# Rescheduling the start and end of a fused attention and FFN kernel: split value-weight preparation, reordered early stores and late loads, and part of the softmax denominator sums moved to the Vector engine

A Trainium2 kernel in raw Bass, reviewed for correctness before it was run.

## The reference

~~~python
import numpy as np
import jax
import jax.numpy as jnp
def _softmax(x, axis=-1):
    return jax.nn.softmax(x, axis=axis)
def _gelu(x):
    return jax.nn.gelu(x, approximate=True)
def _silu(x):
    return jax.nn.silu(x)
def _sigmoid(x):
    return jax.nn.sigmoid(x)
def _layernorm(x, axis=-1, eps=1e-05):
    m = jnp.mean(x, axis=axis, keepdims=True)
    v = jnp.var(x, axis=axis, keepdims=True)
    return (x - m) / jnp.sqrt(v + eps)
def _scatter_add(tgt, idx, src, axis=0):
    return tgt.at[idx].add(src)
def _segment_sum(src, seg, n):
    return jax.ops.segment_sum(src, seg, n)
kernel_name = 'mk_seq_postln_d1_jaxref_r4_6f3937'
def setup_inputs(seed: int=0):
    np.random.seed(seed)
    _w = jnp.asarray
    def _L0_attn_setup():
        import jax, jax.numpy as jnp
        import numpy as np
        D_MODEL = 256
        N_HEADS = 16
        D_HIDDEN = 1024
        BATCH = 2
        N_CTX = 512
        def _split_heads(t, n_heads):
            B, S, D = t.shape
            return t.reshape(B, S, n_heads, D // n_heads).transpose(0, 2, 1, 3)
        key = jax.random.key(seed)
        ks = jax.random.split(key, 4)
        scale = 0.02
        x = jax.random.normal(ks[0], (BATCH, N_CTX, D_MODEL), dtype=jnp.float32)
        Wk = jax.random.normal(ks[1], (D_MODEL, D_MODEL), dtype=jnp.float32) * scale
        bk = jnp.zeros((D_MODEL,), dtype=jnp.float32)
        Wv = jax.random.normal(ks[2], (D_MODEL, D_HIDDEN), dtype=jnp.float32) * scale
        bv = jnp.zeros((D_HIDDEN,), dtype=jnp.float32)
        Wf = jax.random.normal(ks[3], (D_HIDDEN, D_MODEL), dtype=jnp.float32) * scale
        bf = jnp.zeros((D_MODEL,), dtype=jnp.float32)
        return {'x': x, 'Wk': Wk, 'bk': bk, 'Wv': Wv, 'bv': bv, 'Wf': Wf, 'bf': bf}
    _L0_attn_in = _L0_attn_setup()
    def _L0_ffn_setup():
        import jax, jax.numpy as jnp
        import numpy as np
        DIM = 256
        HIDDEN = 768
        SCALE = 1.0 / 127.0
        def _dequant(w_int, dtype):
            return w_int.astype(dtype) * jnp.asarray(SCALE, dtype)
        key = jax.random.key(seed)
        k_x, k_g, k_u, k_d = jax.random.split(key, 4)
        x = jax.random.normal(k_x, (4, 512, DIM), dtype=jnp.float32)
        w_gate = jax.random.randint(k_g, (HIDDEN, DIM), -127, 128, dtype=jnp.int32)
        w_up = jax.random.randint(k_u, (HIDDEN, DIM), -127, 128, dtype=jnp.int32)
        w_down = jax.random.randint(k_d, (DIM, HIDDEN), -127, 128, dtype=jnp.int32)
        return {'x': x, 'w_gate': w_gate, 'w_up': w_up, 'w_down': w_down}
    _L0_ffn_in = _L0_ffn_setup()
    _d = {'L0_attn_x': _L0_attn_in['x'], 'L0_attn_Wk': _L0_attn_in['Wk'], 'L0_attn_bk': _L0_attn_in['bk'], 'L0_attn_Wv': _L0_attn_in['Wv'], 'L0_attn_bv': _L0_attn_in['bv'], 'L0_attn_Wf': _L0_attn_in['Wf'], 'L0_attn_bf': _L0_attn_in['bf'], 'L0_ffn_w_gate': _L0_ffn_in['w_gate'], 'L0_ffn_w_up': _L0_ffn_in['w_up'], 'L0_ffn_w_down': _L0_ffn_in['w_down']}
    _x0 = _d['L0_attn_x']
    _d['L0_attn_x'] = jax.random.normal(jax.random.fold_in(jax.random.key(seed), 1), (8, 1024, 256), dtype=_x0.dtype)
    del _x0
    return _d
def reference(L0_attn_x, L0_attn_Wk, L0_attn_bk, L0_attn_Wv, L0_attn_bv, L0_attn_Wf, L0_attn_bf, L0_ffn_w_gate, L0_ffn_w_up, L0_ffn_w_down):
    def _L0_attn_ref(x, Wk, bk, Wv, bv, Wf, bf):
        import jax, jax.numpy as jnp
        import numpy as np
        D_MODEL = 256
        N_HEADS = 16
        D_HIDDEN = 1024
        BATCH = 2
        N_CTX = 512
        def _split_heads(t, n_heads):
            B, S, D = t.shape
            return t.reshape(B, S, n_heads, D // n_heads).transpose(0, 2, 1, 3)
        B, S, D = x.shape
        H = N_HEADS
        Q = _split_heads(x, H)
        K = _split_heads(x @ Wk + bk, H)
        V = _split_heads(x @ Wv + bv, H)
        causal = jnp.tril(jnp.ones((S, S), dtype=bool))
        mask = jnp.where(causal, 0.0, -jnp.inf).astype(x.dtype)
        scores = jnp.einsum('bhqd,bhkd->bhqk', Q, K) + mask
        attn = jax.nn.softmax(scores, axis=-1)
        o = jnp.einsum('bhqk,bhkd->bhqd', attn, V)
        o = o.transpose(0, 2, 1, 3).reshape(B, S, -1)
        return x + jax.nn.gelu(o, approximate=False) @ Wf + bf
    def _L0_ffn_ref(x, w_gate, w_up, w_down):
        import jax, jax.numpy as jnp
        import numpy as np
        DIM = 256
        HIDDEN = 768
        SCALE = 1.0 / 127.0
        def _dequant(w_int, dtype):
            return w_int.astype(dtype) * jnp.asarray(SCALE, dtype)
        wg = _dequant(w_gate, x.dtype)
        wu = _dequant(w_up, x.dtype)
        wd = _dequant(w_down, x.dtype)
        gate = jnp.einsum('bsd,hd->bsh', x, wg)
        up = jnp.einsum('bsd,hd->bsh', x, wu)
        h = jax.nn.silu(gate) * up
        return jnp.einsum('bsh,dh->bsd', h, wd)
    x = L0_attn_x
    x = _layernorm(x + _L0_attn_ref(x, L0_attn_Wk, L0_attn_bk, L0_attn_Wv, L0_attn_bv, L0_attn_Wf, L0_attn_bf), axis=-1)
    x = _layernorm(x + _L0_ffn_ref(x, L0_ffn_w_gate, L0_ffn_w_up, L0_ffn_w_down), axis=-1)
    return x
_drawn_inputs = setup_inputs
def setup_inputs(seed=0):
    import zlib
    import numpy as np
    out = dict(_drawn_inputs(seed))
    spreads = {'L0_attn_bk': (0.0, 0.8), 'L0_attn_bv': (0.0, 0.372), 'L0_attn_bf': (0.0, 0.1)}
    factors = {'L0_attn_Wk': 5.078, 'L0_attn_Wv': 4.415}
    for name, (base, spread) in spreads.items():
        noise = np.random.default_rng([zlib.crc32(name.encode()), seed]).standard_normal(out[name].shape)
        drawn = base * np.exp(spread * noise) if base else spread * noise
        out[name] = jnp.asarray(drawn.astype(out[name].dtype))
    for name, factor in factors.items():
        out[name] = (out[name] * factor).astype(out[name].dtype)
    return out
~~~

## The kernel before

This version passed the check below.

Parts that the change does not touch are left out, as marked.

~~~python
from contextlib import ExitStack
import concourse.bass as bass
from concourse import mybir
F32 = mybir.dt.float32
F32R = mybir.dt.float32r
BF16 = mybir.dt.bfloat16
F16 = mybir.dt.float16
I32 = mybir.dt.int32
ALU = mybir.AluOpType
ACT = mybir.ActivationFunctionType
AX = mybir.AxisListType
P = 128
BANK = 512
MASKED = -1.0e30
EPS = 1.0e-5
HSCALE = 0.125
SQ = 32
LN_EXP = "natural_log_exp_and_others"
QSCALE = 1.0 / 127.0
HSTEP = 64
SROWS = 48
SHROWS = 2
GT = tuple((0, u) for u in range(4)) + tuple((1, u) for u in range(8))
T_USES = ((0,), (3, 1), (2, 10), (4,), (5,), (6,), (7,), (8,), (11, 9))
S_USES = (((0, 0), (2, 0)), ((4, 0),), ((5, 0),), ((1, 0), (5, 1)), ((6, 0),), ((7, 0),), ((3, 0),), ((4, 1), (6, 1)), ((7, 1),))
S_ORDER = tuple(g for use in S_USES for g in use)
NU = 9
NS = 12
NBURST = 6
RINGP = 3
LEAD = 2
PV_ORDER = (0, 1, 2, 3, 4, 5, 6, 10, 7, 8, 9, 11)
PV_AT = (2, 2, 3, 3, 4, 4, 5, 5, 6, 7, 7, 7)
O0_AT = 4
O1_AT = 8
DEN_AT = 9
DEN_COPY_AT = 10
ALONE = 2
JOB_AT = (4, 5, 6)
EARLY_AT = (0, 1, 2, 3, 7, 8, 9, 10)
EARLY_BANK = (0, 1, 0, 1, 1, 0, 1, 0)
EARLY_WAIT = (-1, 0, 1, 2, 4, 4, 5, 6)
YSCALE = 2048.0
# ... lines 44 to 55 left out
def build(nc, xT, x, Wk, bk, Wv, bv, Wf, bf, wg, wu, wd, out):
    B, D, S = xT.shape
    HV = Wv.shape[1]
    FH = wg.shape[1]
    DH = 16
    H = D // DH
    DV = HV // H
    DC = D // P
    HC = HV // P
    FC = FH // P
    NT = S // P
    PAIRS = B * H // 2
    U = BANK
    UT = U // P
    UNITS = B * S // U
    HPC = P // DH
    assert DH * 8 == P and DV * 2 == P and S == 2 * U and 3 * DH == SROWS and UT == 4
    qd = nc.dram_tensor("q_rows", (3, B, H, DH, S), F32, kind="Internal").ap()
    kd = nc.dram_tensor("k_rows", (3, B, H, DH, S), F32, kind="Internal").ap()
    vd = nc.dram_tensor("v_pairs", (PAIRS, NT, P, P), F32, kind="Internal").ap()
    od = nc.dram_tensor("o_heads", (B, HV, S), F32, kind="Internal").ap()
    sd = nc.dram_tensor("shifts", (PAIRS, 2, SHROWS, S), F32, kind="Internal").ap()
    dd = nc.dram_tensor("denominators", (PAIRS, 2, 2, BANK), F32, kind="Internal").ap()
    rd = nc.dram_tensor("reciprocals", (B, H, S), F32, kind="Internal").ap()
    with ExitStack() as ctx:
        def sb(name, shape, dt, c=ctx):
            return c.enter_context(nc.sbuf_tensor(name, shape, dt))
        def sem(name):
            return ctx.enter_context(nc.semaphore(name))
# ... lines 85 to 115 left out
        RING = 4
        qctx = ExitStack()
        Q = [sb(f"q_stack{i}", [HSTEP + SROWS + SHROWS, S], F32R, qctx) for i in range(RING)]
        qctx.close()
        dn = [dn0, sb("den_wide1", [P, HC, U], F32)]
        K = [sb(f"k_stack{i}", [HSTEP + SROWS + SHROWS, S], F32R) for i in range(RING)]
        V = [sb(f"v_pair{i}", [P, NT, P], F32) for i in range(RING)]
# ... lines 123 to 143 left out
        W = [sb(f"weights{i}", [P, 2, BANK], F32, abctx) for i in range(NU)]
# ... lines 145 to 174 left out
        rg = [ctx.enter_context(nc.psum_tensor(f"ring{i}", [P, 2, BANK], F32)) for i in range(RINGP)]
        oo = [ctx.enter_context(nc.psum_tensor(f"o_acc{i}", [P, BANK], F32)) for i in range(2)]
# ... lines 177 to 258 left out
        JOBS = [("k", c, 0) for c in range(DC)] + [("v", i, hf) for i in range(UT) for hf in range(2)]
        NVB = len(v_banks)
        NJ = len(JOBS)
        NV = NJ - DC
        SHARE = (range(0, 3), range(3, 5), range(5, 8), range(8, 10))
        GROUPS = PAIRS // 4
# ... lines 265 to 289 left out
        MASKED_USES = tuple(i for i, use in enumerate(T_USES) if is_diag(use[0]))
        NM = len(MASKED_USES)
        def masked(t):
            return MASKED_USES.index(use_of(t)) + 1
        def max_count(j):
# ... lines 295 to 297 left out
        ADDS = (1, 2, 3, 10, 7, 8, 9, 11)
        NA = len(ADDS)
        def added(t):
            return ADDS.index(t) + 1
        STEPS_B = PAIRS + 5
        LOOP_B = (STEPS_B, 12, 4, UNITS - ALONE - 4)
        STEPS_C = UNITS + 1
        LOOP_C = (STEPS_C, 3, 2, (UNITS - 6) // 2)
# ... lines 306 to 308 left out
        def _(sp):
            def load_early_x(a):
                sp.dma_start((xt, xt_e)[a][:], xT[a // 2:a // 2 + 1, :, a % 2 * U:a % 2 * U + U].rearrange(
                    "o (c p) t -> (o p) c t", p=P)).then_inc(s_xe[a], 16)
            def store_half(rows, parts, stored, a, c):
                for m, split in enumerate(parts):
                    sp.dma_start(rows.rearrange("m b h d t -> m b (h d) t")[m, a // 2, P * c:P * (c + 1),
                                                                           a % 2 * U:a % 2 * U + U],
                                 split[:, c].bitcast(F32)).then_inc(stored, 16)
            def store_early(a, c):
                hi, lo = ((x_hi, x_lo), (xe_hi, xe_lo))[a]
                sp.wait_ge(s_xes, a + 1)
                store_half(qd, (hi, hi, lo), s_qst if c else s_row0, a, c)
            def store_early_k(a, c):
                hi, lo = ((k_hi, k_lo), (ke_hi, ke_lo))[a]
                sp.wait_ge(s_eks, DC * a + c + 1)
                store_half(kd, (hi, lo, hi), s_kst if c else s_row0, a, c)
            def store_early_v(a, i):
                sp.wait_ge(s_eev, NV * a + 2 * (i + 1))
                put_v(a, i)
            def load_x(a, first=False):
# ... lines 330 to 334 left out
                sp.dma_start(xt[:], xT[bass.ds(a // 2, 1), :, bass.ds(a % 2 * U, U)].rearrange(
                    "o (c p) t -> (o p) c t", p=P)).then_inc(s_xt, 16)
            def store_rows(rows, parts, stored, a):
                for m, split in enumerate(parts):
                    sp.dma_start(rows.rearrange("m b h d t -> m b (h d) t")[m, bass.ds(a // 2, 1), :,
                                                                           bass.ds(a % 2 * U, U)].rearrange(
                        "o (c p) t -> (o p) c t", p=P), split[:].bitcast(F32)).then_inc(stored, 16)
            def store_q(a):
                sp.wait_ge(s_xs, a + 1 - ALONE)
# ... lines 344 to 355 left out
                    "h o t v -> (o t) h v"), vs[:, i].rearrange("t (h v) -> t h v", v=P)
                    ).then_inc(s_vst[i], 16)
            def load_stacks(r, it):
                n = r + RING * it
                slot = r % RING
                if r == 0:
                    sp.wait_ge(s_row0, 16 * 6 * ALONE)
                elif r % 4 == 0:
                    for stored in (s_qst, s_kst):
                        sp.wait_ge(stored, 16 * 3 * (min(r // 4 + 2, UNITS) + it))
                        settle(sp, s_passed["sp"])
                if r >= RING:
                    sp.wait_ge(s_st, NU * (n - RING + 1))
                    settle(sp, s_passed["sp"])
                for stack, rows in ((Q, qd), (K, kd)):
                    for h in range(2):
                        sp.dma_start(stack[slot][HSTEP * h:HSTEP * h + SROWS, :].bitcast(F32),
                                     rows.rearrange("m b h d t -> m (b h) d t")[:, bass.ds(2 * n + h, 1)].rearrange(
                                         "m o d t -> (o d) m t")).then_inc(s_stack[slot], 16)
            def load_v(r, it):
                n = r + RING * it
                slot = r % RING
                if r % 4 == 0:
                    for stored in s_vst:
                        sp.wait_ge(stored, 16 * (min(r // 4 + 2, UNITS) + it))
                        settle(sp, s_passed["sp"])
                if r >= RING:
# ... lines 383 to 409 left out
            def load_den(i):
                for stored in s_dst:
                    sp.wait_ge(stored, 16 * 2 * (i + 1))
                    settle(sp, s_passed["sp"])
                sp.dma_start(den_c[:], dd[bass.ds(4 * i, 4)].rearrange("n h c (p f) -> (n h c p) f", f=8 * S // P)
# ... lines 415 to 420 left out
            def attend(r, it):
# ... lines 422 to 436 left out
                if r == 0:
                    for i in range(2):
                        store_early_v(1, i)
                if r == 1:
                    for i in range(2, UT):
                        store_early_v(1, i)
                    load_v(0, 0)
                    load_v(1, 0)
                if a is not None:
                    if k == 1:
                        store_k(a)
                    if k == 2:
                        store_v(a, 0)
                        if r // 4 + ALONE + 1 < UNITS:
                            load_x(a + 1)
                    if k == 3:
                        store_v(a, 1)
                if r % 4 == 3 and 7 <= r < 4 * GROUPS + 7:
                    load_den((r - 7) // 4 + it)
# ... lines 456 to 462 left out
                if r == 4:
                    sp.dma_start(wf_sb[:], Wf.rearrange("(c p) n -> p c n", p=P)).then_inc(s_w_in, 16)
                if r == PAIRS - 6:
                    sp.wait_ge(s_job, NJ * (UNITS - ALONE))
                    sp.wait_ge(s_xs, UNITS - ALONE)
                    sp.wait_ge(s_qst, 16 * 3 * UNITS)
                    sp.wait_ge(s_kst, 16 * 3 * UNITS)
                    for stored in s_vst:
                        sp.wait_ge(stored, 16 * UNITS)
                    for i in range(2):
                        sp.wait_ge(s_ost[i], 16 * (PAIRS // B // 2))
                    sp.wait_ge(s_rst, 16 * 2)
                    load_rest()
                    load_g(0, 0)
                if r == PAIRS - 4:
                    load_dn(0, 0)
                if r == PAIRS + 1:
                    sp.wait_ge(s_wrest, 3)
                    load_g(1, 0)
            def load_g(r, it):
                b, t0 = unit_of(r, it)
                n = r + 2 * it
                if r >= 2:
                    sp.wait_ge(s_wf, UT * (n - 1))
# ... lines 487 to 493 left out
            def load_dn(r, it):
                b, t0 = unit_of(r, it)
                n = r + 2 * it
                if r >= 2:
                    sp.wait_ge(s_gn, HC * (n - 1))
                    settle(sp, s_passed["sp"])
                for h in range(2):
                    sp.dma_start(dn[r % 2][DV * h:DV * (h + 1)], rd[bass.ds(b, 1), h:H:2, t0:t0 + U].rearrange(
                        "o c t -> (o c) t").partition_broadcast(DV)).then_inc(s_dn[r % 2], 16)
            def load_rest():
                sp.dma_start(wi_in[0][:].rearrange("p (c n) -> p c n", c=DC),
                             wg.rearrange("(c p) n -> p c n", p=P)).then_inc(s_w_in, 16)
                sp.dma_start(wi_in[1][:].rearrange("p (c n) -> p c n", c=DC),
                             wu.rearrange("(c p) n -> p c n", p=P)).then_inc(s_w_in, 16)
                sp.dma_start(wi_in[2][:].rearrange("p (c n) -> p c n", c=FC),
                             wd.rearrange("(c p) n -> p c n", p=P)).then_inc(s_w_in, 16)
            load_early_x(0)
            sp.dma_start(wk_in[:], Wk.rearrange("(c p) n -> p c n", p=P)).then_inc(s_wk_in, 16)
            load_early_x(1)
            sp.dma_start(wv_in[:], Wv.rearrange("(c p) n -> p c n", p=P)).then_inc(s_wv_in, 16)
            sp.dma_start(bk_sb[:], bk).then_inc(s_bk, 16)
            sp.dma_start(bv_sb[:], bv).then_inc(s_w_in, 16)
            sp.dma_start(bf_sb[:], bf.partition_broadcast(P)).then_inc(s_w_in, 16)
            store_early(0, 0)
            store_early(0, 1)
            store_early(1, 0)
            store_early_k(0, 0)
            store_early_k(1, 0)
            store_early(1, 1)
            sp.wait_ge(s_krows, 2 * RING)
            load_stacks(0, 0)
            for a in range(ALONE):
                store_early_k(a, 1)
            load_x(ALONE, True)
            for i in range(UT):
                store_early_v(0, i)
            walk(sp, *LOOP_B, attend)
            for i in range(2):
                sp.wait_ge(s_ost[i], 16 * PAIRS // 2)
            for i in range(2):
                sp.wait_ge(s_dst[i], 16 * PAIRS // 2)
            def finish(r, it):
                n = r + 2 * it
                if r + 2 < UNITS:
                    load_dn(r + 2, it)
# ... lines 539 to 550 left out
            for i in range(2):
                sp.wait_ge(s_out[i], 16 * UNITS // 2)
        @block.gpsimd
        def _(pool):
            pool.memset(ident32[:], 0.0).then_inc(s_blank, 1)
            pool.memset(causal[:], 0.0).then_inc(s_blank, 1)
            pool.wait_ge(s_blank, 2)
            pool.affine_select(out=ident32[:], in_=ident32[:], compare_op=ALU.not_equal, fill=1.0, base=0,
                               pattern=[[-1, P]], channel_multiplier=1).then_inc(s_const, 1)
            last = causal[:, BANK - P:BANK]
            pool.affine_select(out=last, in_=last, compare_op=ALU.is_ge, fill=MASKED, base=0,
                               pattern=[[-1, P]], channel_multiplier=1).then_inc(s_const, 1)
            pool.wait_ge(s_wvhi, 1)
            pool.tensor_tensor(wv_lo[:], wv_in[:], wv_hi[:].bitcast(F32), ALU.subtract).then_inc(s_wvs, 1)
            pool.wait_ge(s_const, 4)
            pool.wait_ge(s_wvs, 1)
            for i in range(RING):
                for h in range(2):
                    if i + h:
                        pool.wait_ge(s_krows, 2 * i + h)
                    low = HSTEP * h + SQ
                    pool.memset(K[i][low:HSTEP * h + SROWS + SHROWS, :].bitcast(F32), -1.0).then_inc(s_krows, 1)
            def mask(i, rt, n):
                pool.wait_ge(s_w, NU * n + i + 1)
                settle(pool, s_passed["pool"])
                if i == 0:
                    if rt >= 2:
                        pool.wait_ge(s_den, n - 1)
                        settle(pool, s_passed["pool"])
                    pool.affine_select(out=acc0[rt % 2][:, :, 0:P], in_=W[0][:, :, 0:P], compare_op=ALU.is_ge, fill=0.0,
                                       base=0, pattern=[[0, 2], [1, P]], channel_multiplier=-1)
                if len(T_USES[i]) == 1:
# ... lines 583 to 588 left out
                pool.affine_select(out=diag, in_=diag, compare_op=ALU.is_ge, fill=0.0, base=0,
                                   pattern=pattern, channel_multiplier=-1).then_inc(s_sel, 1)
            def split_shifts(r, n):
                pool.wait_ge(s_max, NS * (n + 1))
# ... lines 593 to 599 left out
                pool.tensor_tensor(shift_parts[:, :, 1], rowmax[r % 2][:], shift_parts[:, :, 0].bitcast(F32),
                                   ALU.subtract).then_inc(s_shp, 1)
            def x_low(a):
                pool.wait_ge(s_xhi, a + 1 - ALONE)
                settle(pool, s_passed["pool"])
                pool.tensor_tensor(x_lo[:], xt[:], x_hi[:].bitcast(F32), ALU.subtract).then_inc(s_xs, 1)
            def add(t, rt, n):
                c, u = GT[t]
                w = width_of(t)
                acc = (acc0 if c == 0 else acc1)[rt % 2]
                dst = acc[:, :, BANK - w:BANK]
                if is_diag(t):
                    pool.wait_ge(s_sel, NM * n + masked(t))
                else:
                    pool.wait_ge(s_w, NU * n + use_of(t) + 1)
                if t == 10:
                    pool.wait_ge(s_add1, 2 * (n + 1))
                elif t != 1:
                    pool.wait_ge(s_add, NA * n + added(t) - 1)
                other = W[0][:, :, BANK - w:BANK] if t == 1 else dst
                pool.tensor_tensor(dst, other, weights(t), ALU.add).then_inc(s_add, 1)
            def attend(r, it):
                n = r + RING * it
                if 1 <= r <= PAIRS:
                    split_shifts(r - 1, n - 1)
                now, m = LEAD <= r < PAIRS + LEAD, (r - LEAD, n - LEAD)
                if now:
                    mask(0, *m)
                    mask(1, *m)
                if LEAD < r <= PAIRS + LEAD:
                    add(11, r - LEAD - 1, n - LEAD - 1)
                if now:
                    mask(2, *m)
                    add(1, *m)
                    add(2, *m)
                    add(3, *m)
                if r % 4 == 0 and unit_beside(r, it) is not None:
                    x_low(unit_beside(r, it))
                if now:
                    add(10, *m)
                    add(7, *m)
                    mask(7, *m)
                    add(8, *m)
                    mask(8, *m)
                    add(9, *m)
            walk(pool, *LOOP_B, attend)
            def finish(r, it):
                if r >= 1:
                    m = r - 1 + 2 * it
                    for f in range(FC):
                        pool.wait_ge(s_hh, FC * m + f + 1)
                        pool.tensor_tensor(h_lo[:, f], h32[f % 2][:], h_hi[:, f],
                                           ALU.subtract).then_inc(s_hl, 1)
            walk(pool, *LOOP_C, finish)
        @block.tensor
        def _(pe):
# ... lines 656 to 668 left out
                                 (x_lo[:, c, toks], wv_hi[:, c, cols]))
                    for k, (l, m) in enumerate(terms):
                        e = mm(bank, l, m, 3 * c + k == 0, 3 * c + k == last)
                e.then_inc(ready, 1)
            pe.wait_ge(s_wks, 1)
            for a in range(ALONE):
                pe.wait_ge(s_xes, a + 1)
                for j in range(DC):
                    job(j, k_banks[DC * a + j], *((x_hi, x_lo), (xe_hi, xe_lo))[a], s_ej)
            pe.wait_ge(s_wvs, 1)
            for v in range(NV):
                if v >= NVB:
                    pe.wait_ge(s_eev, v - NVB + 1)
                job(DC + v, v_banks[v % NVB], x_hi, x_lo, s_ej)
            pe.wait_ge(s_eks, DC * ALONE)
            pe.wait_ge(s_eev, NV - 2)
            pe.wait_ge(s_const, 4)
            pe.wait_ge(s_krows, 2 * RING)
            def job_beside(r, it, b):
                found = job_at(r, it, b)
                if found is None:
# ... lines 690 to 701 left out
                if b in JOB_AT[:2] and r >= LEAD:
                    pe.wait_ge(s_oev, 2 * (r - LEAD + RING * it) + 1)
                job(i, oo[0][:], x_hi, x_lo, s_job)
            def score(j, r, n, it):
# ... lines 706 to 708 left out
                if r >= LEAD and NU * (r - LEAD) + j > 0:
                    pe.wait_ge(s_w, NU * (n - LEAD) + j)
                elif j >= 2:
                    pe.wait_ge(s_max, NS * n + max_count(j - 2))
# ... lines 713 to 722 left out
                e.then_inc(s_sc, 1)
            def scoreT(i, rt, n, it):
                q, k = Q[rt % RING], K[rt % RING]
                if i == 0:
                    pe.wait_ge(s_shl[rt % RING], 16 * 2 * (rt // RING + it + 1))
                if rt + LEAD < PAIRS and i >= 2:
                    pe.wait_ge(s_max, NS * (n + LEAD) + max_count(i - 2))
                elif rt + LEAD <= PAIRS and i < 2:
                    pe.wait_ge(s_max, NS * (n + LEAD - 1) + max_count(NU + i - 2))
                else:
                    pe.wait_ge(s_w, NU * n + i - 2)
# ... lines 734 to 740 left out
            def weigh(t, r, rp, n, it):
# ... lines 742 to 752 left out
                if is_diag(t):
                    pe.wait_ge(s_sel, NM * n + masked(t))
                for h in range(2):
                    e = mm(oo[c][DV * h:DV * (h + 1), BANK - width_of(t):BANK],
                           V[rp % RING][:, u, DV * h:DV * (h + 1)], weights(t)[:, h], u == 0, u == 4 * c + 3)
                e.then_inc(s_pv, 1)
            def denominators(rn, n):
                pe.wait_ge(s_oev, 2 * (n + 1))
                pe.wait_ge(s_add, NA * (n + 1))
                for h in range(2):
                    for c in range(2):
# ... lines 764 to 817 left out
            def gate_up(r, m):
# ... lines 819 to 822 left out
                for f in range(FC):
                    if r > 0 or f >= 2:
                        pe.wait_ge(s_h, FC * m + f - 1)
                    cols = slice(P * f, P * (f + 1))
                    for ps, w in ((gate_ps[f % 2], wg_sb), (up_ps[f % 2], wu_sb)):
# ... lines 828 to 831 left out
            def down(m):
                for i in range(UT):
                    for f in range(FC):
                        if i == 0:
                            pe.wait_ge(s_hl, FC * m + f + 1)
                        for k, part_ in enumerate((h_hi, h_lo)):
                            e = mm(dn_ps[:, D * i:D * (i + 1)], part_[:, f, P * i:P * (i + 1)], wd_sb[:, f],
# ... lines 839 to 858 left out
        def _(act):
            def copy(o, i):
                return nc.scalar.activation(o, i, ACT.Copy)
            act.preload_act_table_set(LN_EXP)
            def copy_v(j, a, bank):
                what, i, hf = JOBS[j]
                act.wait_ge(s_job, NJ * (a - ALONE) + j + 1)
                if hf == 0:
                    act.wait_ge(s_vst[i], 16 * a)
                copy(vs[:, i, BANK * hf:BANK * (hf + 1)], bank).then_inc(s_ev, 1)
            def x_high(a, first):
                act.wait_ge(s_xt, 16 * (a + 1 - ALONE))
# ... lines 871 to 876 left out
                act.wait_ge(s_qst, 16 * 3 * a)
                copy(x_hi[:], xt[:]).then_inc(s_xhi, 1)
            def k_high(c, a, bank):
                act.wait_ge(s_job, NJ * (a - ALONE) + c + 1)
                act.wait_ge(s_kst, 16 * 3 * a)
                nc.scalar.activation(k_hi[:, c], bank, ACT.Identity, bias=bk_sb[:, c:c + 1]).then_inc(s_khi, 1)
            def copy_early_v(a, v, bank):
                what, i, hf = JOBS[DC + v]
                act.wait_ge(s_ej, DC * ALONE + NV * a + v + 1)
                if a and hf == 0:
                    act.wait_ge(s_vst[i], 16 * a)
                copy(vs[:, i, BANK * hf:BANK * (hf + 1)], bank).then_inc(s_eev, 1)
            act.wait_ge(s_wv_in, 16)
            copy(wv_hi[:], wv_in[:]).then_inc(s_wvhi, 1)
            for v in range(NV):
                copy_early_v(0, v, v_banks[v % NVB])
            act.wait_ge(s_wks, 1)
            act.wait_ge(s_wvs, 1)
            act.wait_ge(s_const, 4)
            def exponent(i, rt, n):
                act.wait_ge(s_st, NU * n + i + 1)
                if rt >= 1:
                    act.wait_ge(s_pv, NS * (n - 1) + max(PV_ORDER.index(t) for t in T_USES[i]) + 1)
                    if i in (3, 4, 5):
                        act.wait_ge(s_add1, 2 * (n - 1) + (1 if i < 5 else 2))
                    else:
                        act.wait_ge(s_add, NA * (n - 1) + max(added(max(t, 1)) for t in T_USES[i]))
                nc.scalar.activation(W[i][:], bank_of("t", i)[:], ACT.Exp).then_inc(s_w, 1)
            def copy_o(c, ro, n, it):
                act.wait_ge(s_pv, NS * n + (NS if c else 4))
                if c == 0 and ro >= 2:
                    act.wait_ge(s_ost[ro % 2], 16 * (ro // 2 + (RING // 2) * it))
                copy(osb[ro % 2][:, BANK * c:BANK * (c + 1)], oo[c][:]).then_inc(s_oev, 1)
            def copy_den(rn, n, it):
                act.wait_ge(s_den, n + 1)
                if rn >= 2:
                    act.wait_ge(s_dst[rn % 2], 16 * (rn // 2 + (RING // 2) * it))
                copy(den_sb[rn % 2][:], oo[1][:]).then_inc(s_dev, 1)
            def gelus(r, n, slices=range(HC)):
                for c in slices:
# ... lines 917 to 952 left out
            def finish(r, it):
                n = r + 2 * it
                if r >= 1:
# ... lines 956 to 960 left out
                    for f in range(FC + 1):
                        if f < FC:
                            act.wait_ge(s_gu, FC * m + f + 1)
                            nc.scalar.activation(sg[f % 2][:], gate_ps[f % 2], ACT.Silu,
                                                 scale=QSCALE / YSCALE).then_inc(s_si, 1)
                        if f > 0:
                            if f == 1 and r >= 2:
                                act.wait_ge(s_dn_ps, UT * m)
                            act.wait_ge(s_h, FC * m + f)
                            copy(h_hi[:, f - 1], h32[(f - 1) % 2][:]).then_inc(s_hh, 1)
                if r + 1 < UNITS:
                    gelus(r + 1, n + 1)
# ... lines 973 to 980 left out
        def _(dve):
# ... lines 982 to 984 left out
            def split_wk():
                dve.wait_ge(s_wk_in, 16)
                v.tensor_copy(wk_hi[:], wk_in[:]).then_inc(s_w_hi, 1)
                dve.wait_ge(s_w_hi, 1)
                v.tensor_tensor(wk_lo[:], wk_in[:], wk_hi[:].bitcast(F32), ALU.subtract).then_inc(s_wks, 1)
            def split_early_x(a):
                landed, hi, lo = ((xt, x_hi, x_lo), (xt_e, xe_hi, xe_lo))[a]
                dve.wait_ge(s_xe[a], 16)
                v.tensor_copy(hi[:], landed[:]).then_inc(s_xeh, 1)
                dve.wait_ge(s_xeh, a + 1)
                v.tensor_tensor(lo[:], landed[:], hi[:].bitcast(F32), ALU.subtract).then_inc(s_xes, 1)
            def split_early_k(a, c):
                hi, lo = ((k_hi, k_lo), (ke_hi, ke_lo))[a]
                bank = k_banks[DC * a + c]
                dve.wait_ge(s_ej, DC * a + c + 1)
                v.tensor_scalar(hi[:, c], bank, bk_sb[:, c:c + 1], None, ALU.add).then_inc(s_ekh, 1)
                dve.wait_ge(s_ekh, DC * a + c + 1)
                v.scalar_tensor_tensor(lo[:, c], bank, bk_sb[:, c:c + 1], hi[:, c].bitcast(F32),
                                       ALU.add, ALU.subtract).then_inc(s_eks, 1)
            def ffn_weights():
                dve.wait_ge(s_w_in, 16 * 6)
                for dst, src in ((wg_sb, wi_in[0]), (wu_sb, wi_in[1]), (wd_sb, wi_in[2])):
                    v.tensor_copy(dst[:].rearrange("p c n -> p (c n)"), src[:]).then_inc(s_wrest, 1)
            def k_part2(a, c, bank):
                dve.wait_ge(s_khi, DC * (a - ALONE) + c + 1)
                v.scalar_tensor_tensor(k_lo[:, c], bank, bk_sb[:, c:c + 1], k_hi[:, c].bitcast(F32),
                                       ALU.add, ALU.subtract).then_inc(s_ks, 1)
            split_early_x(0)
            split_wk()
# ... lines 1014 to 1039 left out
            def shift_turn(r, n):
# ... lines 1041 to 1044 left out
                v.transpose(shiftT[:].bitcast(F32),
                            shift_parts[:].rearrange("p h m u -> p (h m u)").bitcast(F32)).then_inc(s_shs, 1)
            def begin_sum(rt, n):
                dve.wait_ge(s_w, NU * n + use_of(5) + 1)
                if rt >= 2:
                    dve.wait_ge(s_den, n - 1)
                v.tensor_tensor(acc1[rt % 2][:], weights(4), weights(5), ALU.add).then_inc(s_add1, 1)
            def carry_sum(rt, n):
                dve.wait_ge(s_w, NU * n + use_of(6) + 1)
                dve.wait_ge(s_add1, 2 * n + 1)
                v.tensor_tensor(acc1[rt % 2][:], acc1[rt % 2][:], weights(6), ALU.add).then_inc(s_add1, 1)
            def reciprocals(i, first):
                dve.wait_ge(s_dcl, 16 * (i + 1))
                if not first:
                    dve.wait_ge(s_rst, 16 * i)
                v.reciprocal(den_r[:], den_c[:]).then_inc(s_rec, 1)
            def norm(r, it, slices):
                n = r + 2 * it
                for c in slices:
                    if c == 0:
                        dve.wait_ge(s_dn[r % 2], 32 * (r // 2 + it + 1))
                        dve.wait_ge(s_g[r % 2], 16 * (r // 2 + it + 1))
                    v.tensor_tensor(g[r % 2][:, c], g[r % 2][:, c], dn[r % 2][:, c], ALU.mult).then_inc(s_gn, 1)
            def attend(r, it):
                n = r + RING * it
                a, k = unit_beside(r, it), r % 4
                for b in range(NBURST):
                    ended = job_ended(r, it, b)
                    if ended and ended[0] < DC:
                        k_part2(ended[1], ended[0], oo[0][:])
                    if b == 4 and LEAD <= r < PAIRS + LEAD:
                        carry_sum(r - LEAD, n - LEAD)
                    for what, j in uses(b):
                        if what == "s" and r < PAIRS:
                            top(j, r, n)
                    if b == 2 and LEAD <= r < PAIRS + LEAD:
                        begin_sum(r - LEAD, n - LEAD)
                    if b == 1 and 1 <= r <= PAIRS:
                        shift_turn(r - 1, n - 1)
                    if b in (2, 4) and r == PAIRS:
                        norm(0, 0, range(2 * b - 4, 2 * b))
                    if b == 0 and r == PAIRS:
                        ffn_weights()
                    if b == 0 and k == 0 and 8 <= r < 4 * GROUPS + 4:
                        reciprocals((r - 8) // 4 + it, r == 8)
            walk(dve, *LOOP_B, attend)
            wf_ps, yt_ps, dn_ps = (rg[i][:].rearrange("p h n -> p (h n)") for i in (0, 1, 1))
            up_ps = [rg[2][:, 1], oo[1][:]]
            def statistics(i, src, made_, count):
                dve.wait_ge(made_, count)
                return v.bn_stats(stats[:, i], src)
            def finish(r, it):
                n = r + 2 * it
                w, f0 = r < UNITS, r >= 1
                def add_x(tiles):
                    for i in tiles:
                        dve.wait_ge(s_wf, UT * n + (i | 1) + 1)
                        v.tensor_tensor(y_pre[:, i], wf_ps[:, D * i:D * (i + 1)], xn[r % 2][:, i],
                                        ALU.add).then_inc(s_y, 1)
                if f0:
                    m = n - 1
                    for c in range(DC):
                        dve.wait_ge(s_yh, DC * m + c + 1)
                        v.scalar_tensor_tensor(y_lo[:, c], yt_ps[:, BANK * c:BANK * (c + 1)], YSCALE, y_hi[:, c],
                                               ALU.mult, ALU.subtract).then_inc(s_yl, 1)
                if w:
                    dve.wait_ge(s_xn[r % 2], 16 * (r // 2 + it + 1))
                    v.scalar_tensor_tensor(xn[r % 2][:], xn[r % 2][:], 2.0,
                                           bf_sb[:].unsqueeze(1).to_broadcast([P, UT, D]),
                                           ALU.mult, ALU.add).then_inc(s_x2, 1)
                    dve.wait_ge(s_x2, n + 1)
                    if r > 0:
                        dve.wait_ge(s_yn, UT * n)
                    add_x((0, 1))
                if f0:
                    if r >= 2:
                        dve.wait_ge(s_zn, UT * m)
                    for f in range(FC):
                        dve.wait_ge(s_si, FC * m + f + 1)
                        if r >= 2 or f >= 2:
                            dve.wait_ge(s_hl, FC * m + f - 1)
                        v.scalar_tensor_tensor(h32[f % 2][:], up_ps[f % 2], QSCALE * HSCALE / YSCALE, sg[f % 2][:],
                                               ALU.mult, ALU.mult).then_inc(s_h, 1)
# ... lines 1128 to 1136 left out
                if f0:
                    for i in range(UT):
                        dve.wait_ge(s_dn_ps, UT * m + (i | 1) + 1)
                        v.scalar_tensor_tensor(z_pre[:, i], dn_ps[:, D * i:D * (i + 1)], QSCALE / HSCALE,
                                               y[(r - 1) % 2][:, i], ALU.mult, ALU.add).then_inc(s_z, 1)
                if f0:
                    for i in range(UT):
# ... lines 1144 to 1153 left out
                v.scalar_tensor_tensor(newt[:, 0, sl], mv[:, sl, 1], EPS, rstd0[:, sl],
                                       ALU.add, ALU.mult).then_inc(s_nw, 1)
                dve.wait_ge(s_nw, 4 * n + 1)
                v.tensor_tensor(newt[:, 1, sl], newt[:, 0, sl], rstd0[:, sl], ALU.mult).then_inc(s_nw, 1)
                dve.wait_ge(s_nw, 4 * n + 2)
                v.tensor_scalar(newt[:, 2, sl], newt[:, 1, sl], -0.5, 1.5, ALU.mult, ALU.add).then_inc(s_nw, 1)
                dve.wait_ge(s_nw, 4 * n + 3)
                v.tensor_tensor(rstd[:, sl], newt[:, 2, sl], rstd0[:, sl], ALU.mult).then_inc(s_nw, 1)
                dve.wait_ge(s_nw, 4 * n + 4)
                if w:
                    for i in range(UT):
                        v.tensor_scalar(y[r % 2][:, i], y_pre[:, i], mv[:, i, 0:1], rstd[:, i:i + 1],
                                        ALU.subtract, ALU.mult).then_inc(s_yn, 1)
                if r == 0:
                    reciprocals(GROUPS - 1, False)
                if f0:
                    if r >= 3:
                        dve.wait_ge(s_out[(r - 1) % 2], 16 * ((r - 1) // 2 + it))
                    for i in range(UT):
                        a = UT + i
                        v.tensor_scalar(z[(r - 1) % 2][:, i], z_pre[:, i], mv[:, a, 0:1], rstd[:, a:a + 1],
                                        ALU.subtract, ALU.mult).then_inc(s_zn, 1)
            walk(dve, *LOOP_C, finish)
def kernel(**inputs):
# ... lines 1178 to 1192 left out
    args = [nc.dram_tensor(f"in_{n}", v.shape, mybir.dt.from_np(v.dtype), kind="ExternalInput").ap()
            for n, v in arrays.items()]
    out = nc.dram_tensor("out", (x.shape[0] * x.shape[1], x.shape[2]), F32, kind="ExternalOutput").ap()
# ... lines 1196 to 1199 left out
~~~

## The change

The change shortens the start-up and the tail of the attention phase. At the start, the low part of `Wv` is made in two column halves after the `K` constant rows are filled, early `V` and `K` stores are interleaved, and the fifth pair's stack load waits only for the two units it reads. At the end, the FFN weight, `g` and denominator loads are spread over more steps, and the first normalisation and weight copies move later. For the last two pairs, the Vector engine takes the first three denominator additions from GpSimd, handing over through `s_add`.

~~~diff
--- before.py
+++ after.py
@@ -361,9 +361,9 @@
                 if r == 0:
                     sp.wait_ge(s_row0, 16 * 6 * ALONE)
                 elif r % 4 == 0:
                     for stored in (s_qst, s_kst):
-                        sp.wait_ge(stored, 16 * 3 * (min(r // 4 + 2, UNITS) + it))
+                        sp.wait_ge(stored, 16 * 3 * (min(r // 4 + 2, UNITS) + it if r > 4 else ALONE))
                         settle(sp, s_passed["sp"])
                 if r >= RING:
                     sp.wait_ge(s_st, NU * (n - RING + 1))
                     settle(sp, s_passed["sp"])
@@ -442,9 +442,9 @@
                         store_early_v(1, i)
                     load_v(0, 0)
                     load_v(1, 0)
                 if a is not None:
-                    if k == 1:
+                    if k == 1 and r > 1 or r == 3:
                         store_k(a)
                     if k == 2:
                         store_v(a, 0)
                         if r // 4 + ALONE + 1 < UNITS:
@@ -471,11 +471,14 @@
                         sp.wait_ge(stored, 16 * UNITS)
                     for i in range(2):
                         sp.wait_ge(s_ost[i], 16 * (PAIRS // B // 2))
                     sp.wait_ge(s_rst, 16 * 2)
-                    load_rest()
+                    load_rest((0, 1))
+                if r == PAIRS - 5:
+                    load_rest((2,))
+                if r == PAIRS - 4:
                     load_g(0, 0)
-                if r == PAIRS - 4:
+                if r == PAIRS - 2:
                     load_dn(0, 0)
                 if r == PAIRS + 1:
                     sp.wait_ge(s_wrest, 3)
                     load_g(1, 0)
@@ -499,15 +502,12 @@
                     settle(sp, s_passed["sp"])
                 for h in range(2):
                     sp.dma_start(dn[r % 2][DV * h:DV * (h + 1)], rd[bass.ds(b, 1), h:H:2, t0:t0 + U].rearrange(
                         "o c t -> (o c) t").partition_broadcast(DV)).then_inc(s_dn[r % 2], 16)
-            def load_rest():
-                sp.dma_start(wi_in[0][:].rearrange("p (c n) -> p c n", c=DC),
-                             wg.rearrange("(c p) n -> p c n", p=P)).then_inc(s_w_in, 16)
-                sp.dma_start(wi_in[1][:].rearrange("p (c n) -> p c n", c=DC),
-                             wu.rearrange("(c p) n -> p c n", p=P)).then_inc(s_w_in, 16)
-                sp.dma_start(wi_in[2][:].rearrange("p (c n) -> p c n", c=FC),
-                             wd.rearrange("(c p) n -> p c n", p=P)).then_inc(s_w_in, 16)
+            def load_rest(which):
+                for i in which:
+                    sp.dma_start(wi_in[i][:].rearrange("p (c n) -> p c n", c=(DC, DC, FC)[i]),
+                                 (wg, wu, wd)[i].rearrange("(c p) n -> p c n", p=P)).then_inc(s_w_in, 16)
             load_early_x(0)
             sp.dma_start(wk_in[:], Wk.rearrange("(c p) n -> p c n", p=P)).then_inc(s_wk_in, 16)
             load_early_x(1)
             sp.dma_start(wv_in[:], Wv.rearrange("(c p) n -> p c n", p=P)).then_inc(s_wv_in, 16)
@@ -521,13 +521,15 @@
             store_early_k(1, 0)
             store_early(1, 1)
             sp.wait_ge(s_krows, 2 * RING)
             load_stacks(0, 0)
-            for a in range(ALONE):
-                store_early_k(a, 1)
+            store_early_v(0, 0)
+            store_early_k(0, 1)
+            store_early_v(0, 1)
+            store_early_k(1, 1)
+            store_early_v(0, 2)
             load_x(ALONE, True)
-            for i in range(UT):
-                store_early_v(0, i)
+            store_early_v(0, 3)
             walk(sp, *LOOP_B, attend)
             for i in range(2):
                 sp.wait_ge(s_ost[i], 16 * PAIRS // 2)
             for i in range(2):
@@ -559,18 +561,24 @@
                                pattern=[[-1, P]], channel_multiplier=1).then_inc(s_const, 1)
             last = causal[:, BANK - P:BANK]
             pool.affine_select(out=last, in_=last, compare_op=ALU.is_ge, fill=MASKED, base=0,
                                pattern=[[-1, P]], channel_multiplier=1).then_inc(s_const, 1)
-            pool.wait_ge(s_wvhi, 1)
-            pool.tensor_tensor(wv_lo[:], wv_in[:], wv_hi[:].bitcast(F32), ALU.subtract).then_inc(s_wvs, 1)
             pool.wait_ge(s_const, 4)
-            pool.wait_ge(s_wvs, 1)
             for i in range(RING):
                 for h in range(2):
                     if i + h:
                         pool.wait_ge(s_krows, 2 * i + h)
                     low = HSTEP * h + SQ
                     pool.memset(K[i][low:HSTEP * h + SROWS + SHROWS, :].bitcast(F32), -1.0).then_inc(s_krows, 1)
+            pool.wait_ge(s_krows, 2 * RING)
+            for hf in range(2):
+                cols = slice(BANK * hf, BANK * (hf + 1))
+                pool.wait_ge(s_wvhi, hf + 1)
+                if hf:
+                    pool.wait_ge(s_wvs, hf)
+                pool.tensor_tensor(wv_lo[:, :, cols], wv_in[:, :, cols], wv_hi[:, :, cols].bitcast(F32),
+                                   ALU.subtract).then_inc(s_wvs, 1)
+            pool.wait_ge(s_wvs, 2)
             def mask(i, rt, n):
                 pool.wait_ge(s_w, NU * n + i + 1)
                 settle(pool, s_passed["pool"])
                 if i == 0:
@@ -613,8 +621,10 @@
                 else:
                     pool.wait_ge(s_w, NU * n + use_of(t) + 1)
                 if t == 10:
                     pool.wait_ge(s_add1, 2 * (n + 1))
+                    if rt >= PAIRS - 2:
+                        pool.wait_ge(s_add, NA * n + added(3))
                 elif t != 1:
                     pool.wait_ge(s_add, NA * n + added(t) - 1)
                 other = W[0][:, :, BANK - w:BANK] if t == 1 else dst
                 pool.tensor_tensor(dst, other, weights(t), ALU.add).then_inc(s_add, 1)
@@ -629,11 +639,11 @@
                 if LEAD < r <= PAIRS + LEAD:
                     add(11, r - LEAD - 1, n - LEAD - 1)
                 if now:
                     mask(2, *m)
-                    add(1, *m)
-                    add(2, *m)
-                    add(3, *m)
+                    if r < PAIRS:
+                        for t in (1, 2, 3):
+                            add(t, *m)
                 if r % 4 == 0 and unit_beside(r, it) is not None:
                     x_low(unit_beside(r, it))
                 if now:
                     add(10, *m)
@@ -674,10 +684,11 @@
             for a in range(ALONE):
                 pe.wait_ge(s_xes, a + 1)
                 for j in range(DC):
                     job(j, k_banks[DC * a + j], *((x_hi, x_lo), (xe_hi, xe_lo))[a], s_ej)
-            pe.wait_ge(s_wvs, 1)
             for v in range(NV):
+                if v < 2:
+                    pe.wait_ge(s_wvs, v + 1)
                 if v >= NVB:
                     pe.wait_ge(s_eev, v - NVB + 1)
                 job(DC + v, v_banks[v % NVB], x_hi, x_lo, s_ej)
             pe.wait_ge(s_eks, DC * ALONE)
@@ -886,13 +897,15 @@
                 if a and hf == 0:
                     act.wait_ge(s_vst[i], 16 * a)
                 copy(vs[:, i, BANK * hf:BANK * (hf + 1)], bank).then_inc(s_eev, 1)
             act.wait_ge(s_wv_in, 16)
-            copy(wv_hi[:], wv_in[:]).then_inc(s_wvhi, 1)
+            for hf in range(2):
+                cols = slice(BANK * hf, BANK * (hf + 1))
+                copy(wv_hi[:, :, cols], wv_in[:, :, cols]).then_inc(s_wvhi, 1)
             for v in range(NV):
                 copy_early_v(0, v, v_banks[v % NVB])
             act.wait_ge(s_wks, 1)
-            act.wait_ge(s_wvs, 1)
+            act.wait_ge(s_wvs, 2)
             act.wait_ge(s_const, 4)
             def exponent(i, rt, n):
                 act.wait_ge(s_st, NU * n + i + 1)
                 if rt >= 1:
@@ -1052,8 +1065,16 @@
             def carry_sum(rt, n):
                 dve.wait_ge(s_w, NU * n + use_of(6) + 1)
                 dve.wait_ge(s_add1, 2 * n + 1)
                 v.tensor_tensor(acc1[rt % 2][:], acc1[rt % 2][:], weights(6), ALU.add).then_inc(s_add1, 1)
+            def first_half_sum(rt, n):
+                for t in (1, 2, 3):
+                    w = width_of(t)
+                    dst = acc0[rt % 2][:, :, BANK - w:BANK]
+                    dve.wait_ge(s_sel, NM * n + masked(t))
+                    dve.wait_ge(s_add, NA * n + added(t) - 1)
+                    v.tensor_tensor(dst, W[0][:, :, BANK - w:BANK] if t == 1 else dst, weights(t), ALU.add
+                                    ).then_inc(s_add, 1)
             def reciprocals(i, first):
                 dve.wait_ge(s_dcl, 16 * (i + 1))
                 if not first:
                     dve.wait_ge(s_rst, 16 * i)
@@ -1076,15 +1097,17 @@
                         carry_sum(r - LEAD, n - LEAD)
                     for what, j in uses(b):
                         if what == "s" and r < PAIRS:
                             top(j, r, n)
+                    if b == 2 and PAIRS <= r < PAIRS + LEAD:
+                        first_half_sum(r - LEAD, n - LEAD)
                     if b == 2 and LEAD <= r < PAIRS + LEAD:
                         begin_sum(r - LEAD, n - LEAD)
                     if b == 1 and 1 <= r <= PAIRS:
                         shift_turn(r - 1, n - 1)
-                    if b in (2, 4) and r == PAIRS:
-                        norm(0, 0, range(2 * b - 4, 2 * b))
-                    if b == 0 and r == PAIRS:
+                    if b in (3, 4) and r == PAIRS + 1:
+                        norm(0, 0, range(4 * b - 12, 4 * b - 8))
+                    if b == 1 and r == PAIRS:
                         ffn_weights()
                     if b == 0 and k == 0 and 8 <= r < 4 * GROUPS + 4:
                         reciprocals((r - 8) // 4 + it, r == 8)
             walk(dve, *LOOP_B, attend)
~~~

## The check

The check is the build for the chip, then a run in the instruction-level simulator with its race detector on. The run must end, and the outputs must be finite and agree with the reference within bounds. The ways it can end:

A. it passes
B. a data race: two accesses to the same memory (SBUF, PSUM or DRAM) that nothing orders, a PSUM bank conflict among them
C. a semaphore race: a wait that different increments can meet, or an increment or clear that is not ordered with a wait and can change what the wait sees
D. deadlock or hang: instructions wait on each other for ever, whether the build finds the cycle, the simulator stops, or the run times out
E. NaN or inf turns up in an output or on the way
F. wrong values: finite, but they differ from the reference by more than the check allows
G. a read of memory that was never written or still holds another tile's data, or an access out of bounds
H. the build refuses the kernel: no space, an operand or instruction that the hardware rules do not allow, or a check of the builder such as low-precision accumulation
I. the chip stops the program with an error

## The review, before the run

Sizes: PAIRS=64, UNITS=16, ALONE=2, RING=4, LEAD=2, NA=8, NM=5, NU=9. Loop B takes r=12..15 with a loop index. Steps 52..68 are unrolled, so every edit for r>=58 uses plain integers.

**Denominator sums on two engines (highest risk).**
- For rt=62 and 63, GpSimd skips t=1,2,3 (`if r < PAIRS`) and the Vector engine does them (`PAIRS <= r < PAIRS + LEAD`). The two conditions are complementary, so each pair still gives 8 increments.
- `s_add` order for pair n: the Vector engine's t=1 waits for 8n, which is GpSimd's `add(11)` of pair n-1. Then t=2 waits for 8n+1 and t=3 for 8n+2. GpSimd's t=10 waits for `NA * n + added(3)` = 8n+3, and t=7 for 8n+4. The increments are totally ordered, so no wait has two ways to be met.
- `acc0[rt % 2]` reuse: `masked(1)` is 2, so t=1 follows `mask(1)`. That follows `mask(0)`, which waited for `s_den` >= n-1. The first write covers columns 128..511, while `mask(0)` fills 0..127.
- `W[0..2]` reuse: `exponent` waits for 8(n-1)+1, +3 and +4, so the Vector engine's reads are covered. Denominator matmuls wait for 8(n+1).
- Cycle hunt at r=64: the Vector engine needs masks 0..2 of pair 62 and `add(11)` of 61. GpSimd reaches both before it waits for `s_add1` in `add(10)`. `begin_sum` and `carry_sum` follow on the Vector engine and need exponents 4 and 5 of pair 62. Those need `s_add1` from pair 61, finished at r=63.
- At r=65, exponents 0 and 1 of pair 63 need counts that the Vector engine gave at r=64. No cycle.

**Wait of `load_stacks` at r=4.**
- Pairs 4..7 are heads 8..15 of batch 0, that is, c=1 of units 0 and 1. Those are 2·48=96 on each of `s_qst` and `s_kst`, so the lower wait is enough.
- Unit 2's stores use the same semaphores. `x_high(2)` waits for `s_qst` >= 96 and `k_high(.,2)` for `s_kst` >= 96 before the data of those stores exists. Their increments cannot stand in for the early ones.
- At r=8 the wait is 192, with `store_k(3)` at r=5. Moving `store_k(2)` to r=3 still precedes `k_high(0,3)` at step 4. The margin is smaller, but SP's step 3 should need only work up to step 3.

**Halved `Wv` split.**
- v=0 is hf=0 and waits for `s_wvs` >= 1; v=1 is hf=1 and waits for 2; later jobs inherit both. GpSimd waits for `s_wvhi` hf+1 per half. ACT and GpSimd wait for 2 before the attention loop, which protects whatever later reuses `wv_in`.
- GpSimd now fills `K` first. It needs `s_const` >= 4, and none of the shown producers depends on `s_wvs`. `load_stacks(0, 0)` may now write `Q[0]` and `K[0]` while `wv_in` is still being read. That is a race only if those regions share memory. The allocation lines are partly left out, but the ACT and GpSimd waits suggest that `wv_in` lies under buffers used later, such as `W`. This place deserves the least trust.

**Early stores.** `store_early_v(0, 0..2)` needs `s_eev` 2, 4 and 6. The PE and ACT produce these without `load_x(ALONE)` or the `s_kst` stores. `load_stacks(0, 0)` still comes first, so `s_row0` stays ordered before `load_x`.

**Late loads and normalisation.**
- The releases waited for at r=58 precede all the moved loads on SP.
- `s_w_in` still reaches 96 (bv, bf, wf and three FFN weights).
- `norm` at r=65 covers range(0,4) and range(4,8), with `s_dn` 32 and `s_g` 16 issued at r=62 and r=60. A cycle would need ACT to run gelus before pair 63's exponents. Its code is partly hidden, but gelu and exp sit in different table sets, so that order is unlikely.
- `load_g(1, 0)` at r=65 waits for `s_wrest`, given at r=64.

**Shapes and numerics.** Slices have the same rank as before, all operands start at partition 0, and the fp32 sums keep their order.

Chances: A 82%, B 6%, C 3%, D 5%, E 1%, F 1%, G 1%, H 1%, I 0%.

Forecast: A.

## The result

The version passed the check. It also gave the right result on a Trainium2 chip.

## An earlier try

An earlier version of this change deadlocked:

~~~text
DeadlockException: Deadlock detected!
simulate(): machine quiescent with 5 timeline(s) still parked — deadlock:
  core 0 I-11459: parked on SemWait { wait: SyncWait { sync_type: semaphore, id: 146, ant_name: Some("scores_ready"), wait_mode: sem_ge_imm, wait_value: Some(37), wait_reg: None }, receive_overhead_ns: 11 }
  core 0 I-173: parked on SemWait { wait: SyncWait { sync_type: semaphore, id: 132, ant_name: Some("k_stored"), wait_mode: sem_ge_imm, wait_value: Some(144), wait_reg: None }, receive_overhead_ns: 0 }
  core 0 I-1759: parked on SemWait { wait: SyncWait { sync_type: semaphore, id: 156, ant_name: Some("weights_made"), wait_mode: sem_ge_imm, wait_value: Some(19), wait_reg: None }, receive_overhead_ns: 8 }
  core 0 I-3861: parked on SemWait { wait: SyncWait { sync_type: semaphore, id: 153, ant_name: Some("shift_rows_loaded2"), wait_mode: sem_ge_imm, wait_value: Some(32), wait_reg: None }, receive_overhead_ns: 12 }
  core 0 I-9156: parked on SemWait { wait: SyncWait { sync_type: semaphore, id: 155, ant_name: Some("scoresT_ready"), wait_mode: sem_ge_imm, wait_value: Some(19), wait_reg: None }, receive_overhead_ns: 4 }
  Core 0: SP waits for an instruction of its own.
[cut]
~~~

From that version to this one:

~~~diff
--- before.py
+++ after.py
@@ -356,19 +356,19 @@
                     "h o t v -> (o t) h v"), vs[:, i].rearrange("t (h v) -> t h v", v=P)
                     ).then_inc(s_vst[i], 16)
             def load_stacks(r, it):
                 n = r + RING * it
                 slot = r % RING
                 if r == 0:
                     sp.wait_ge(s_row0, 16 * 6 * ALONE)
                 elif r % 4 == 0:
                     for stored in (s_qst, s_kst):
-                        sp.wait_ge(stored, 16 * 3 * (min(r // 4 + 2, UNITS) + it))
+                        sp.wait_ge(stored, 16 * 3 * (min(r // 4 + 2, UNITS) + it if r > 4 else ALONE))
                         settle(sp, s_passed["sp"])
                 if r >= RING:
                     sp.wait_ge(s_st, NU * (n - RING + 1))
                     settle(sp, s_passed["sp"])
                 for stack, rows in ((Q, qd), (K, kd)):
                     for h in range(2):
                         sp.dma_start(stack[slot][HSTEP * h:HSTEP * h + SROWS, :].bitcast(F32),
                                      rows.rearrange("m b h d t -> m (b h) d t")[:, bass.ds(2 * n + h, 1)].rearrange(
                                          "m o d t -> (o d) m t")).then_inc(s_stack[slot], 16)
~~~

## Which parts matter

Each of these was run through the same check:

- the change without its part at lines 475 to 529 (from `load_rest()`) of the kernel before: passed the check
- the change without its part at lines 563 to 573 (from `pool.wait_ge(s_wvhi, 1)`) of the kernel before: failed with a data race ("RaceCondition: Single-core race (core 0) / READ(wv_hi) without proper synchronization with prior op WRITE(wv_hi) which is Activation instruction #2, but this READ is only synchronized with Activation instructions through #1. / Prior Instruction I-9016 : ACT Activation out=[dt.float32r@wv_hi_set+512:[[2048, 128], [1024, 2], [1, 512]]] in=[dt.float32@wv_in_set+512:[[2048, 128], [1024, 2], [1, 512]], 0, 1, 0] func=ActivationFunctionType.Copy  update:S[wv_hi_ready]++1")
- the change without its part at lines 890 to 894 (from `copy(wv_hi[:], wv_in[:]).then_inc(s_wvhi, 1)`) of the kernel before: deadlocked ("DeadlockException: Deadlock detected! / simulate(): machine quiescent with 47 timeline(s) still parked — deadlock: /   core 0 I-11253: parked on SemWait { wait: SyncWait { sync_type: semaphore, id: 146, ant_name: Some("scores_ready"), wait_mode: sem_ge_imm, wait_value: Some(1), wait_reg: None }, receive_overhead_ns: 11 }")

## Why

**Stack load at r=4.** This is the place the earlier try decides. Both tries store unit 2's `K` rows at r=3: `if k == 1 and r > 1 or r == 3:`. The earlier try kept the old wait, `16 * 3 * (min(r // 4 + 2, UNITS) + it)`. At r=4 that is 48·3 = 144, the value in the report: "k_stored", `wait_value: Some(144)`.

Before `store_k(2)`, only `store_early_k(0, 1)` and `store_early_k(1, 1)` add to `s_kst`. Each adds 48, so it stands at 96. The call site of `load_stacks` is left out, but the report says "SP waits for an instruction of its own". So the r=4 wait stands ahead of `store_k(2)` in SP's code, and the missing 48 can come only from there. The other four parked waits follow from a stopped SP. Their values fit pairs 2 and 4: 19 is 9·2+1, 37 is 9·4+1, and 32 is `s_shl` for pair 2.

The new wait, `if r > 4 else ALONE`, asks for 96. That is also enough data. Pairs 4 to 7 are heads 8 to 15 of batch 0, which are the `c=1` halves of units 0 and 1, three DMAs each. Unit 2 is batch 1. Later increments cannot make up the 96 early, because ACT waits for `s_qst` and `s_kst` >= `16 * 3 * a` = 96 before it makes unit 2's data. This matters because the Trainium skill's DMA page says two DMAs in flight on one semaphore can satisfy a count before the first has landed.

**Halved `Wv` split.** ACT now copies two halves, each with `then_inc(s_wvhi, 1)`, and GpSimd waits `pool.wait_ge(s_wvhi, hf + 1)`.
- With the old GpSimd side, one whole-tensor subtract waited for 1. The run failed with a race on `wv_hi`: ACT's copy at offset 512 was not covered.
- With the old ACT side, `s_wvhi` ends at 1. GpSimd's second half waits for 2, and nothing later raises it. That run deadlocked.

So the two sides must change together. PE waits for `v + 1` at v=0 and v=1, which are the two column halves, so each job finds its half of `wv_lo` ready.

**Denominator sums.** For pairs 62 and 63, GpSimd skips t=1,2,3 under `if r < PAIRS`, and the Vector engine does them under `PAIRS <= r < PAIRS + LEAD`. Each pair still gives 8 increments.

The hand-over wait is `pool.wait_ge(s_add, NA * n + added(3))`, 8n+3. It states the order outright. GpSimd's t=10 also waits for `s_add1` >= 2(n+1), whose last increment comes from `carry_sum`, later in the Vector engine's code than the three additions, so t=10 already stood behind their waits. No run removed the hand-over wait.

There is no cycle. GpSimd issues masks 0 to 2 and the previous pair's `add(11)` before it blocks in `add(10)`. The Vector engine's own chain waits on `s_add` between additions, which the Trainium skill's VectorE page lists among the cures for a stale same-engine read after write.

**Late loads and early stores.** The run without lines 475 to 529 passed. Spreading the FFN loads and interleaving the early `V` and `K` stores is therefore not needed for the result. `s_w_in` still reaches 96 either way.

**Not settled.** No run removed the Vector engine's additions, the moved `norm` or the moved `ffn_weights`. `load_stacks(0, 0)` is no longer behind the `wv_lo` subtract, because the `s_krows` memsets now come first. The race detector found nothing there, but the allocation lines that would show why are left out.

## On a chip

The version also gave the right result on a Trainium2 chip, so no doubt about its values was found there. Whether it is faster is not shown. The Trainium skill's SBUF page says a Vector instruction with two SBUF inputs and a GpSimd instruction that reads SBUF contend for a shared port, so that the later one to issue waits until the first has finished, and `first_half_sum` adds such Vector instructions beside GpSimd's work.

## The review in hindsight

The forecast of A was right. The deciding steps were the `s_add` count (8n+3 before t=10, complementary conditions at r=64) and the r=4 arithmetic: 96 on `s_qst` and `s_kst`, with `x_high(2)` and `k_high(.,2)` blocking any early increment.

One gap is real. The review judged the lower wait only as "enough". It did not say that, once `store_k(2)` moves to r=3, the old 144 can no longer be met, so the lower wait is required. It passed over the same ground with "The margin is smaller, but SP's step 3 should need only work up to step 3". The earlier try shows that this was the critical spot. The call that places `load_stacks` ahead of the store is in lines left out, so that order could not be read directly.

The review gave least trust to `wv_in` sharing memory with the stacks. The passing run reported no race there.

## What to carry to other kernels

When a store moves later in an engine's code, list every earlier wait in that same engine that counts its increments. One wait that still asks for the old count is a deadlock, as the 144 at r=4 was. When a count is lowered, check both that it covers the data read and that no other increment can fill it first. When one producer instruction is split in two, each with its own increment, change its consumers' waits in the same edit: here one side alone gave a race and the other alone a deadlock.
